# A change to a kernel

A Trainium2 kernel in Tile for eight cores. Each change is traced through the code before it is run; then its result is given, and at the end why.

## The inputs

From the reference program:

~~~python
kernel_name = 'mk_seq_postln_d1_jaxref_r8_218c4b'
~~~

The reference program's inputs, by name, type and shape, before any split over the cores:

~~~text
L0_attn_x: bfloat16 [16, 256, 128]
L0_attn_ln0_w: bfloat16 [128]
L0_attn_ln0_b: bfloat16 [128]
L0_attn_ln1_w: bfloat16 [128]
L0_attn_ln1_b: bfloat16 [128]
L0_attn_ln2_w: bfloat16 [128]
L0_attn_ln2_b: bfloat16 [128]
L0_attn_time_decay: bfloat16 [128]
L0_attn_time_first: bfloat16 [128]
L0_attn_tmk: bfloat16 [128]
L0_attn_tmv: bfloat16 [128]
L0_attn_tmr: bfloat16 [128]
L0_attn_Wk: bfloat16 [128, 128]
L0_attn_Wv: bfloat16 [128, 128]
L0_attn_Wr: bfloat16 [128, 128]
L0_attn_Wo: bfloat16 [128, 128]
L0_attn_cmk: bfloat16 [128]
L0_attn_cmr: bfloat16 [128]
L0_attn_Wfk: bfloat16 [512, 128]
L0_attn_Wfr: bfloat16 [128, 128]
L0_attn_Wfv: bfloat16 [128, 512]
L0_ffn_Ws1: bfloat16 [128, 512]
L0_ffn_bs1: bfloat16 [512]
L0_ffn_Ws2: bfloat16 [256, 128]
L0_ffn_bs2: bfloat16 [128]
L0_ffn_We1: bfloat16 [12, 128, 768]
L0_ffn_be1: bfloat16 [12, 768]
L0_ffn_We2: bfloat16 [12, 384, 128]
L0_ffn_be2: bfloat16 [12, 128]
L0_ffn_Wr: bfloat16 [128, 12]
L0_ffn_br: bfloat16 [12]
~~~

## The kernel

This version passes the check below. Lines that stand in the diff are not repeated here, as marked.

~~~python
# ... lines 1 to 3 stand in the diff
from concourse.libnrt import get_dma_mask_from_physical, logical_to_physical_core_id
F32 = mybir.dt.float32
F32R = mybir.dt.float32r
# ... lines 7 to 18 stand in the diff
    nc = tc.nc
# ... lines 20 to 363 stand in the diff
~~~

## The check

Each version is built for the chip and then run in the instruction-level simulator with its race detector on. The run must end, and the outputs must be finite and agree with the reference within bounds. A version can fail by a data race, a semaphore race, a deadlock, NaN or inf, wrong values, a read of memory that it has not written, or a refusal by the build. The simulator fills memory that was never written with NaN and refuses most reads of bytes that still belong to an earlier tile. Tile gives a tile its slot at its first write; tiles of one tag take their slots in the order in which the code first writes them, while other ready work may be reordered; a deadlock over slots is found when the kernel is built.

## Change 1, to the kernel above

~~~diff
--- before.py
+++ after.py
@@ -1,3 +1,4 @@
+import contextlib
 import concourse.bass as bass
 from concourse import mybir
 from concourse.masks import make_identity
@@ -7,12 +8,11 @@
 BF16 = mybir.dt.bfloat16
 ALU = mybir.AluOpType
 AF = mybir.ActivationFunctionType
-AX = mybir.AxisListType
 ENG = mybir.EngineType
 E = 12
-HR = 384
 EPS = 1e-5
 T = 256
+GRP = 2
 def input_shard_spec():
     return {"L0_attn_x": (("core_a", "core_b", "hbm"), None, None)}
 def kernel(tc, ins, outs):
@@ -20,344 +20,386 @@
     A = lambda n: ins["L0_attn_" + n]
     M = lambda n: ins["L0_ffn_" + n]
     out = outs[0]
-    import contextlib
+    def nosync(later, earlier, why):
+        tc.add_manual_dep(later.ins, earlier.ins.name, mybir.DependencyInfo(mybir.DependencyClass.NoSync, mybir.DependencyReason.DATA), reason=why)
     with contextlib.ExitStack() as st:
         const = st.enter_context(tc.sbuf_pool(name="const", bufs=1))
-        wk = st.enter_context(tc.sbuf_pool(name="wk", bufs=2))
-        gp = st.enter_context(tc.sbuf_pool(name="gp", bufs=3))
+        gp = st.enter_context(tc.sbuf_pool(name="gp", bufs=4))
         dram = st.enter_context(tc.tile_pool(name="dram", bufs=1, space=bass.MemoryType.DRAM))
         ps = st.enter_context(tc.psum_pool(name="ps", bufs=1))
-        recv = const.tile([128, 7, 2, T], BF16, name="recv")
-        nc.gpsimd.memset(recv[:], 0.0)
+        sb = lambda name, shape, dt=F32: const.tile(shape, dt, name=name)
+        recv = [sb(f"recv{s}", [128, 7, T], BF16) for s in range(2)]
+        eps = sb("eps", [128, 1])
+        nc.vector.memset(eps[:], EPS)
+        mhalf = sb("mhalf", [128, 2])
+        nc.vector.memset(mhalf[:], -0.5)
+        warm = sb("warm", [128, 1])
+        nc.scalar.activation(out=warm[:], in_=eps[:], func=AF.Exp)
+        nc.scalar.activation(out=warm[:], in_=eps[:], func=AF.Ln)
         xt = []
         for s in range(2):
-            x = const.tile([128, 2, 128], BF16, name=f"x{s}")
-            nc.sync.dma_start(out=x[:], in_=A("x")[s].rearrange("(j p) c -> p j c", p=128))
+            x = sb(f"x{s}", [128, 2, 128], BF16)
+            nc.sync.dma_start(out=x[:], in_=A("x")[s].rearrange("(p j) c -> p j c", j=2))
             xt.append(x)
-        def bcast_row(name, ap, n, eng):
-            t = const.tile([128, n], BF16, name=name)
-            eng.dma_start(out=t[:], in_=ap[None, :].to_broadcast([128, n]))
-            return t
-        w0b = bcast_row("w0b", A("ln0_w"), 128, nc.scalar)
-        b0b = bcast_row("b0b", A("ln0_b"), 128, nc.scalar)
         def load(name, ap, shape, eng):
-            t = const.tile(shape, BF16, name=name)
+            t = sb(name, shape, BF16)
             eng.dma_start(out=t[:], in_=ap)
             return t
-        cols_names = ["ln1_w", "ln1_b", "tmk", "tmv", "tmr", "time_decay", "time_first", "ln2_w", "ln2_b", "cmk", "cmr"]
-        cols = const.tile([128, len(cols_names)], BF16, name="cols")
+        w0b = load("w0b", A("ln0_w")[None, :].to_broadcast([128, 128]), [128, 128], nc.scalar)
+        b0b = load("b0b", A("ln0_b")[None, :].to_broadcast([128, 128]), [128, 128], nc.scalar)
         Wk = load("Wk", A("Wk")[:, :], [128, 128], nc.sync)
         Wv = load("Wv", A("Wv")[:, :], [128, 128], nc.scalar)
-        Wr = load("Wr", A("Wr")[:, :], [128, 128], nc.sync)
-        for i, n in enumerate(cols_names[:7]):
+        Wr = load("Wr", A("Wr")[:, :], [128, 128], nc.scalar)
+        early = ["tmk", "ln1_w", "ln1_b", "time_decay", "time_first", "tmv", "tmr"]
+        late = ["ln2_w", "ln2_b", "cmk", "cmr"]
+        cols = sb("cols", [128, 11], BF16)
+        for i, n in enumerate(early):
             nc.sync.dma_start(out=cols[:, i : i + 1], in_=A(n)[:, None])
-        w127 = const.tile([E, 768], BF16, name="w127")
-        nc.gpsimd.dma_start(out=w127[:], in_=M("We1")[:, 127, :])
-        ws127 = const.tile([1, 512], BF16, name="ws127")
-        nc.gpsimd.dma_start(out=ws127[:], in_=M("Ws1")[127:128, :])
-        Wo = load("Wo", A("Wo")[:, :], [128, 128], nc.sync)
-        for i, n in enumerate(cols_names[7:]):
-            nc.sync.dma_start(out=cols[:, 7 + i : 8 + i], in_=A(n)[:, None])
-        Wfk = load("Wfk", A("Wfk").rearrange("(b p) c -> p b c", p=128), [128, 4, 128], nc.sync)
-        Wfr = load("Wfr", A("Wfr")[:, :], [128, 128], nc.sync)
-        Wfv = load("Wfv", A("Wfv")[:, :], [128, 512], nc.sync)
-        identf = const.tile([128, 128], F32, name="identf")
+        identf = sb("identf", [128, 128])
         make_identity(nc, identf[:])
-        ident = const.tile([128, 128], BF16, name="ident")
+        ident = sb("ident", [128, 128], BF16)
         nc.vector.tensor_copy(out=ident[:], in_=identf[:])
-        neg = const.tile([E, 768], BF16, name="neg")
-        nc.vector.tensor_scalar_mul(out=neg[:], in0=w127[:], scalar1=-1.0)
-        negs = const.tile([1, 512], BF16, name="negs")
-        nc.vector.tensor_scalar_mul(out=negs[:], in0=ws127[:], scalar1=-1.0)
-        dneg = dram.tile([E, 768], BF16, name="dneg")
-        dnegs = dram.tile([1, 512], BF16, name="dnegs")
-        nc.sync.dma_start(out=dneg[:], in_=neg[:])
-        nc.sync.dma_start(out=dnegs[:], in_=negs[:])
-        Wra = const.tile([128, E], BF16, name="Wra")
-        nc.sync.dma_start(out=Wra[:], in_=M("Wr")[:, :])
-        wrb = const.tile([128, E], BF16, name="wrb")
-        nc.sync.dma_start(out=wrb[:], in_=M("Wr")[127:128, :].to_broadcast([128, E]))
-        nc.vector.tensor_tensor(out=Wra[:], in0=Wra[:], in1=wrb[:], op=ALU.subtract)
-        nc.sync.dma_start(out=Wra[127:128, :], in_=M("br")[None, :])
-        Ws1 = const.tile([128, 512], BF16, name="Ws1")
-        nc.sync.dma_start(out=Ws1[:], in_=dnegs[:].to_broadcast([128, 512]))
-        nc.gpsimd.dma_start(out=Ws1[0:127, :], in_=M("Ws1")[0:127, :], accum_op=ALU.add)
-        nc.sync.dma_start(out=Ws1[127:128, :], in_=M("bs1")[None, :])
-        We1, We2 = [], []
-        Ws2 = load("Ws2", M("Ws2").rearrange("(b p) d -> p b d", p=128), [128, 2, 128], nc.sync)
-        b2 = const.tile([E + 1, 128], BF16, name="b2")
-        nc.sync.dma_start(out=b2[0:E, :], in_=M("be2")[:, :])
-        nc.sync.dma_start(out=b2[E : E + 1, :], in_=M("bs2")[None, :])
-        for e in range(E):
-            t = const.tile([128, 768], BF16, name=f"We1_{e}")
-            nc.sync.dma_start(out=t[:], in_=dneg[e : e + 1, :].to_broadcast([128, 768]))
-            nc.gpsimd.dma_start(out=t[0:127, :], in_=M("We1")[e, 0:127, :], accum_op=ALU.add)
-            nc.sync.dma_start(out=t[127:128, :], in_=M("be1")[e : e + 1, :])
-            We1.append(t)
-            We2.append(load(f"We2_{e}", M("We2")[e].rearrange("(b p) d -> p b d", p=128), [128, 3, 128], nc.sync))
-        colf = const.tile([128, 11], F32, name="colf")
-        C = {n: colf[:, i : i + 1] for i, n in enumerate(cols_names)}
-        nc.vector.tensor_copy(out=colf[:, 0:7], in_=cols[:, 0:7])
-        nc.vector.tensor_copy(out=colf[:, 7:11], in_=cols[:, 7:11])
-        om = const.tile([128, 11], F32, name="om")
-        nc.vector.tensor_scalar(out=om[:, 0:7], in0=cols[:, 0:7], scalar1=-1.0, scalar2=1.0, op0=ALU.mult, op1=ALU.add)
-        nc.vector.tensor_scalar(out=om[:, 7:11], in0=cols[:, 7:11], scalar1=-1.0, scalar2=1.0, op0=ALU.mult, op1=ALU.add)
-        OM = {n: om[:, i : i + 1] for i, n in enumerate(cols_names)}
-        wdec = const.tile([128, 1], F32, name="wdec")
+        w127 = load("w127", M("We1")[:, 127, :], [E, 768], nc.gpsimd)
+        ws127 = load("ws127", M("Ws1")[127:128, :], [1, 512], nc.gpsimd)
+        colf = sb("colf", [128, 11])
+        om = sb("om", [128, 11])
+        C = {n: colf[:, i : i + 1] for i, n in enumerate(early + late)}
+        OM = {n: om[:, i : i + 1] for i, n in enumerate(early + late)}
+        def prep_cols(a, b):
+            nc.vector.tensor_copy(out=colf[:, a:b], in_=cols[:, a:b])
+            nc.vector.tensor_scalar(out=om[:, a:b], in0=cols[:, a:b], scalar1=-1.0, scalar2=1.0, op0=ALU.mult, op1=ALU.add)
+        prep_cols(0, 7)
+        wdec = sb("wdec", [128, 1])
         nc.scalar.activation(out=wdec[:], in_=C["time_decay"], func=AF.Exp)
         nc.vector.tensor_scalar_mul(out=wdec[:], in0=wdec[:], scalar1=-1.0)
-        mhalf = const.tile([128, 2], F32, name="mhalf")
-        nc.vector.memset(mhalf[:], -0.5)
-        pt1 = ps.tile([128, 3, 128], BF16, name="pt1", tag="mm", bufs=3)
-        for i, w in enumerate((Wk, Wv, Wr)):
-            nc.tensor.transpose(pt1[:, i, :], w[:], ident[:])
         AB = {}
-        for i, n in enumerate(("tmk", "tmv", "tmr")):
-            a = const.tile([128, 128], F32R, name=f"A_{n}")
-            b = const.tile([128, 128], F32R, name=f"B_{n}")
-            nc.scalar.activation(out=a[:], in_=pt1[:, i, :], func=AF.Copy, scale=C[n])
-            nc.scalar.activation(out=b[:], in_=pt1[:, i, :], func=AF.Copy, scale=OM[n])
+        for n, w in (("tmk", Wk), ("tmv", Wv), ("tmr", Wr)):
+            pt = ps.tile([128, 128], BF16, name="pw_" + n, tag="m", bufs=2)
+            nc.tensor.transpose(pt[:], w[:], ident[:])
+            a = sb(f"A_{n}", [128, 128], F32R)
+            b = sb(f"B_{n}", [128, 128], F32R)
+            nc.scalar.activation(out=a[:], in_=pt[:], func=AF.Copy, scale=C[n])
+            nc.scalar.activation(out=b[:], in_=pt[:], func=AF.Copy, scale=OM[n])
             AB[n] = (a, b)
-        pt2 = ps.tile([128, 6, 128], BF16, name="pt2", tag="mm", bufs=3)
-        for i in range(4):
-            nc.tensor.transpose(pt2[:, i, :], Wfv[:, i * 128 : (i + 1) * 128], ident[:])
-        nc.tensor.transpose(pt2[:, 4, :], Wo[:], ident[:])
-        nc.tensor.transpose(pt2[:, 5, :], Wfr[:], ident[:])
-        WT = const.tile([128, 5, 128], F32R, name="WT")
-        nc.scalar.activation(out=WT[:], in_=pt2[:, 0:5, :], func=AF.Copy, scale=0.5)
-        frA = const.tile([128, 128], F32R, name="frA")
-        frB = const.tile([128, 128], F32R, name="frB")
-        nc.scalar.activation(out=frA[:], in_=pt2[:, 5, :], func=AF.Copy, scale=C["cmr"])
-        nc.scalar.activation(out=frB[:], in_=pt2[:, 5, :], func=AF.Copy, scale=OM["cmr"])
-        pt3 = ps.tile([128, 4, 128], BF16, name="pt3", tag="mm", bufs=3)
-        for i in range(4):
-            nc.tensor.transpose(pt3[:, i, :], Wfk[:, i, :], ident[:])
-        fkA = const.tile([128, 4, 128], F32R, name="fkA")
-        fkB = const.tile([128, 4, 128], F32R, name="fkB")
-        nc.scalar.activation(out=fkA[:], in_=pt3[:], func=AF.Copy, scale=C["cmk"])
-        nc.scalar.activation(out=fkB[:], in_=pt3[:], func=AF.Copy, scale=OM["cmk"])
-        def ln_stats(src, tag):
-            s6 = wk.tile([128, 2, 6], F32, name="s6", tag="s6" + tag)
-            mv = wk.tile([128, 2, 2], F32, name="mv", tag="mv" + tag)
-            for j in range(2):
-                nc.vector.bn_stats(out=s6[:, j, :], in_=src[:, j, :])
-            for j in range(2):
-                nc.vector.bn_aggr(out=mv[:, j, :], in_=s6[:, j, :])
-            ve = wk.tile([128, 2], F32, name="ve", tag="ve" + tag)
-            nc.vector.tensor_scalar_add(out=ve[:], in0=mv[:, :, 1], scalar1=EPS)
-            r = wk.tile([128, 2], F32, name="r", tag="r" + tag)
-            nc.gpsimd.tensor_tensor(out=r[:], in0=ve[:], in1=mhalf[:], op=ALU.pow)
-            return mv, r
-        def normalize(dst, src, mv, r, eng, n=128):
-            for j in range(2):
-                eng.tensor_scalar(out=dst[:, j, 0:n], in0=src[:, j, 0:n], scalar1=mv[:, j, 0:1], scalar2=r[:, j : j + 1], op0=ALU.subtract, op1=ALU.mult)
-        def to_channels(hn, wname, bname):
-            pt = ps.tile([128, T], F32, name="pt", tag="mm", bufs=3)
-            for j in range(2):
-                nc.tensor.transpose(pt[:, j * 128 : (j + 1) * 128], hn[:, j, :], identf[:])
-            h = wk.tile([128, T + 2], F32R, name="h")
-            nc.vector.memset(h[:, 0:2].bitcast(F32), 0.0)
-            nc.scalar.activation(out=h[:, 2 : T + 2], in_=pt[:], func=AF.Identity, scale=C[wname], bias=C[bname])
-            return h
-        st_y = [None, None]
+        FF = {}
+        def prep_ffn():
+            Wo = load("Wo", A("Wo")[:, :], [128, 128], nc.sync)
+            for i, n in enumerate(late):
+                nc.sync.dma_start(out=cols[:, 7 + i : 8 + i], in_=A(n)[:, None])
+            Wfk = load("Wfk", A("Wfk").rearrange("(b p) c -> p b c", p=128), [128, 4, 128], nc.sync)
+            Wfr = load("Wfr", A("Wfr")[:, :], [128, 128], nc.sync)
+            Wfv = load("Wfv", A("Wfv")[:, :], [128, 512], nc.sync)
+            prep_cols(7, 11)
+            pt2 = ps.tile([128, 6, 128], BF16, name="pt2", tag="m", bufs=2)
+            nc.tensor.transpose(pt2[:, 4, :], Wo[:], ident[:])
+            for i in range(4):
+                nc.tensor.transpose(pt2[:, i, :], Wfv[:, i * 128 : (i + 1) * 128], ident[:])
+            nc.tensor.transpose(pt2[:, 5, :], Wfr[:], ident[:])
+            FF["WT"] = WT = sb("WT", [128, 5, 128], F32R)
+            nc.scalar.copy(out=WT[:], in_=pt2[:, 0:5, :])
+            FF["frA"] = frA = sb("frA", [128, 128], F32R)
+            FF["frB"] = frB = sb("frB", [128, 128], F32R)
+            nc.scalar.activation(out=frA[:], in_=pt2[:, 5, :], func=AF.Copy, scale=C["cmr"])
+            nc.scalar.activation(out=frB[:], in_=pt2[:, 5, :], func=AF.Copy, scale=OM["cmr"])
+            pt3 = ps.tile([128, 4, 128], BF16, name="pt3", tag="m", bufs=2)
+            for i in range(4):
+                nc.tensor.transpose(pt3[:, i, :], Wfk[:, i, :], ident[:])
+            FF["fkA"] = fkA = sb("fkA", [128, 4, 128], F32R)
+            FF["fkB"] = fkB = sb("fkB", [128, 4, 128], F32R)
+            nc.scalar.activation(out=fkA[:], in_=pt3[:], func=AF.Copy, scale=C["cmk"])
+            nc.scalar.activation(out=fkB[:], in_=pt3[:], func=AF.Copy, scale=OM["cmk"])
+        MW = {}
+        def prep_moe():
+            neg = sb("neg", [E, 768], BF16)
+            nc.gpsimd.tensor_scalar_mul(out=neg[:], in0=w127[:], scalar1=-1.0)
+            negs = sb("negs", [1, 512], BF16)
+            nc.gpsimd.tensor_scalar_mul(out=negs[:], in0=ws127[:], scalar1=-1.0)
+            dneg = dram.tile([E, 768], BF16, name="dneg")
+            dnegs = dram.tile([1, 512], BF16, name="dnegs")
+            nc.sync.dma_start(out=dneg[:], in_=neg[:])
+            nc.sync.dma_start(out=dnegs[:], in_=negs[:])
+            Ws1 = sb("Ws1", [128, 512], BF16)
+            nc.sync.dma_start(out=Ws1[0:127, :], in_=dnegs[:].to_broadcast([127, 512]))
+            nc.gpsimd.dma_start(out=Ws1[0:127, :], in_=M("Ws1")[0:127, :], accum_op=ALU.add)
+            nc.sync.dma_start(out=Ws1[127:128, :], in_=M("bs1")[None, :])
+            Wra = sb("Wra", [128, E], BF16)
+            nc.sync.dma_start(out=Wra[:], in_=M("Wr")[:, :])
+            wrb = load("wrb", M("Wr")[127:128, :].to_broadcast([128, E]), [128, E], nc.sync)
+            nc.gpsimd.tensor_tensor(out=Wra[:], in0=Wra[:], in1=wrb[:], op=ALU.subtract)
+            nc.sync.dma_start(out=Wra[127:128, :], in_=M("br")[None, :])
+            Ws2 = load("Ws2", M("Ws2").rearrange("(b p) d -> p b d", p=128), [128, 2, 128], nc.sync)
+            b2 = sb("b2", [E + 1, 128], BF16)
+            nc.sync.dma_start(out=b2[0:E, :], in_=M("be2")[:, :])
+            nc.sync.dma_start(out=b2[E : E + 1, :], in_=M("bs2")[None, :])
+            We1, We2 = [], []
+            for g in range(E // GRP):
+                e0, e1 = g * GRP, (g + 1) * GRP
+                t = sb(f"We1_{g}", [128, GRP, 768], BF16)
+                nc.sync.dma_start(out=t[0:127], in_=dneg[e0:e1, :][None].to_broadcast([127, GRP, 768]))
+                nc.gpsimd.dma_start(out=t[0:127], in_=M("We1")[e0:e1, 0:127, :].rearrange("e d h -> d e h"), accum_op=ALU.add)
+                nc.sync.dma_start(out=t[127:128], in_=M("be1")[e0:e1, :][None])
+                w = load(f"We2_{g}", M("We2")[e0:e1].rearrange("e (b p) d -> p (e b) d", p=128), [128, GRP * 3, 128], nc.sync)
+                for i in range(GRP):
+                    We1.append(t[:, i, :])
+                    We2.append(w[:, 3 * i : 3 * i + 3, :])
+            MW.update(Ws1=Ws1, Wra=Wra, Ws2=Ws2, b2=b2, We1=We1, We2=We2)
+        state = [None, None]
         def attn(s):
+            P = lambda name, shape, dt=F32: ps.tile(shape, dt, name=name, tag=("ga"[P0.pop(0)] if s == 0 else "m"), bufs=2)
+            P0 = [i % 2 for i in range(40)]
+            W = lambda name, shape, dt=F32: sb(f"{name}_{s}", shape, dt)
+            def ln_stats(src, id, act):
+                s6 = W("s6" + id, [128, 2, 6])
+                mv = W("mv" + id, [128, 2, 2])
+                for j in range(2):
+                    nc.vector.bn_stats(out=s6[:, j, :], in_=src[:, j, :])
+                for j in range(2):
+                    nc.vector.bn_aggr(out=mv[:, j, :], in_=s6[:, j, :])
+                r = W("r" + id, [128, 2])
+                if act:
+                    lv = W("lv" + id, [128, 2])
+                    nc.scalar.activation(out=lv[:], in_=mv[:, :, 1], func=AF.Ln, bias=eps[:])
+                    nc.scalar.activation(out=r[:], in_=lv[:], func=AF.Exp, scale=-0.5)
+                else:
+                    ve = W("ve" + id, [128, 2])
+                    nc.vector.tensor_scalar_add(out=ve[:], in0=mv[:, :, 1], scalar1=EPS)
+                    nc.gpsimd.tensor_tensor(out=r[:], in0=ve[:], in1=mhalf[:], op=ALU.pow)
+                return mv, r
+            def normalize(dst, src, mv, r, eng, n=128):
+                for j in range(2):
+                    eng.tensor_scalar(out=dst[:, j, 0:n], in0=src[:, j, 0:n], scalar1=mv[:, j, 0:1], scalar2=r[:, j : j + 1], op0=ALU.subtract, op1=ALU.mult)
+            def to_channels(hn, id, wname, bname):
+                pt = P("pt" + id, [128, 2, 128])
+                for j in range(2):
+                    nc.tensor.transpose(pt[:, j, :], hn[:, j, :], identf[:])
+                h = W("h" + id, [128, T + 2], F32R)
+                nc.vector.memset(h[:, 0:2].bitcast(F32), 0.0)
+                nc.scalar.activation(out=h[:, 2 : T + 2].rearrange("c (p j) -> c j p", j=2), in_=pt[:], func=AF.Identity, scale=C[wname], bias=C[bname])
+                return h
             x = xt[s]
-            mv0, r0 = ln_stats(x, "a")
-            x0 = wk.tile([128, 2, 128], F32, name="x0")
+            mv0, r0 = ln_stats(x, "0", True)
+            x0 = W("x0", [128, 2, 128])
             for j in range(2):
                 nc.vector.scalar_tensor_tensor(out=x0[:, j, :], in0=x[:, j, :], scalar=mv0[:, j, 0:1], in1=w0b[:], op0=ALU.subtract, op1=ALU.mult)
                 nc.vector.scalar_tensor_tensor(out=x0[:, j, :], in0=x0[:, j, :], scalar=r0[:, j : j + 1], in1=b0b[:], op0=ALU.mult, op1=ALU.add)
-            mv1, r1 = ln_stats(x0, "a")
-            hn = wk.tile([128, 2, 128], F32, name="hn")
+            mv1, r1 = ln_stats(x0, "1", True)
+            hn = W("hn", [128, 2, 128])
             normalize(hn, x0, mv1, r1, nc.vector)
-            h = to_channels(hn, "ln1_w", "ln1_b")
-            pk = ps.tile([128, T], F32, name="pk", tag="mm", bufs=3)
-            pvr = ps.tile([128, 2, T], F32, name="pvr", tag="mm", bufs=3)
+            h = to_channels(hn, "1", "ln1_w", "ln1_b")
+            pk = P("pk", [128, T])
+            pvr = P("pvr", [128, 2, T])
             for dst, n in ((pk[:], "tmk"), (pvr[:, 0, :], "tmv"), (pvr[:, 1, :], "tmr")):
                 a, b = AB[n]
                 nc.tensor.matmul(dst, lhsT=a[:], rhs=h[:, 2 : T + 2], start=True, stop=False)
                 nc.tensor.matmul(dst, lhsT=b[:], rhs=h[:, 1 : T + 1], start=False, stop=True)
-            pp = wk.tile([128, T + 1], F32, name="pp")
+            pp = W("pp", [128, T + 1])
             nc.vector.memset(pp[:, 0:1], -1e38)
             nc.vector.tensor_tensor_scan(out=pp[:, 1 : T + 1], data0=wdec[:, 0:1].to_broadcast([128, T]), data1=pk[:], initial=-1e38, op0=ALU.add, op1=ALU.max)
-            d = wk.tile([128, T], F32, name="d")
+            v = W("v", [128, T])
+            nc.scalar.copy(out=v[:], in_=pvr[:, 0, :])
+            er = W("er", [128, T])
+            nc.scalar.activation(out=er[:], in_=pvr[:, 1, :], func=AF.Exp, scale=-1.0)
+            nc.gpsimd.tensor_scalar(out=er[:], in0=er[:], scalar1=1e16, scalar2=1.0, op0=ALU.min, op1=ALU.add)
+            d = W("d", [128, T])
             nc.vector.tensor_tensor(out=d[:], in0=pk[:], in1=pp[:, 0:T], op=ALU.subtract)
-            q = wk.tile([128, 4, T], F32, name="q")
             wd, tf = wdec[:, 0:1], C["time_first"]
+            q = W("q", [128, 4, T])
             nc.vector.tensor_scalar(out=q[:, 0, :], in0=d[:], scalar1=wd, scalar2=0.0, op0=ALU.subtract, op1=ALU.min)
-            nc.vector.tensor_scalar(out=q[:, 2, :], in0=d[:], scalar1=wd, scalar2=0.0, op0=ALU.subtract, op1=ALU.max)
-            nc.vector.tensor_scalar(out=q[:, 1, :], in0=d[:], scalar1=tf, scalar2=0.0, op0=ALU.add, op1=ALU.min)
-            nc.vector.tensor_scalar(out=q[:, 3, :], in0=d[:], scalar1=tf, scalar2=0.0, op0=ALU.add, op1=ALU.max)
-            ex = wk.tile([128, 6, T], F32, name="ex")
-            nc.scalar.activation(out=ex[:, 1:4:2, :], in_=q[:, 0:2, :], func=AF.Exp)
-            xl = nc.scalar.activation(out=ex[:, 4:6, :], in_=q[:, 2:4, :], func=AF.Exp, scale=-1.0)
-            th = wk.tile([128, T], F32, name="th")
-            nc.scalar.activation(out=th[:], in_=pvr[:, 1, :], func=AF.Tanh, scale=0.5)
-            nc.vector.tensor_tensor(out=ex[:, 0:3:2, :], in0=ex[:, 1:4:2, :], in1=pvr[:, 0:1, :].to_broadcast([128, 2, T]), op=ALU.mult)
-            ab = wk.tile([128, 2, T + 1], F32, name="ab")
+            nc.gpsimd.tensor_scalar(out=q[:, 3, :], in0=d[:], scalar1=tf, scalar2=0.0, op0=ALU.add, op1=ALU.max)
+            nc.vector.tensor_scalar(out=q[:, 1, :], in0=d[:], scalar1=wd, scalar2=0.0, op0=ALU.subtract, op1=ALU.max)
+            nc.vector.tensor_scalar(out=q[:, 2, :], in0=d[:], scalar1=tf, scalar2=0.0, op0=ALU.add, op1=ALU.min)
+            ex = W("ex", [128, 4, T])
+            for i, sc in ((0, 1.0), (1, -1.0), (2, 1.0), (3, -1.0)):
+                nc.scalar.activation(out=ex[:, i, :], in_=q[:, i, :], func=AF.Exp, scale=sc)
+            ab = W("ab", [128, 2, T + 1])
             nc.vector.memset(ab[:, :, 0:1], 0.0)
-            for i in range(2):
-                nc.vector.tensor_tensor_scan(out=ab[:, i, 1 : T + 1], data0=ex[:, 4, :], data1=ex[:, i, :], initial=0.0, op0=ALU.mult, op1=ALU.add)
-            nd = wk.tile([128, 2, T], F32, name="nd")
-            nc.vector.tensor_tensor(out=nd[:], in0=ab[:, :, 0:T], in1=ex[:, 5:6, :].to_broadcast([128, 2, T]), op=ALU.mult)
-            nc.vector.tensor_tensor(out=nd[:], in0=nd[:], in1=ex[:, 2:4, :], op=ALU.add)
-            rec = wk.tile([128, T], F32, name="rec")
-            nc.vector.reciprocal(out=rec[:], in_=nd[:, 1, :])
-            nc.vector.scalar_tensor_tensor(out=nd[:, 0, :], in0=th[:], scalar=1.0, in1=nd[:, 0, :], op0=ALU.add, op1=ALU.mult)
-            sat = wk.tile([128, T], F32R, name="sat")
-            nc.vector.tensor_tensor(out=sat[:], in0=nd[:, 0, :], in1=rec[:], op=ALU.mult)
-            po = ps.tile([128, 2, 128], F32, name="po", tag="mm", bufs=3)
-            for j in range(2):
-                nc.tensor.matmul(po[:, j, :], lhsT=sat[:, j * 128 : (j + 1) * 128], rhs=WT[:, 4, :], start=True, stop=True)
-            x1 = wk.tile([128, 2, 128], F32, name="x1")
-            nc.vector.tensor_tensor(out=x1[:], in0=po[:], in1=x0[:], op=ALU.add)
-            xx = wk.tile([128, 2, 128], F32, name="xx")
-            nc.gpsimd.tensor_tensor(out=xx[:], in0=x1[:], in1=x[:], op=ALU.add)
-            mv2, r2 = ln_stats(x1, "a")
-            hn2 = wk.tile([128, 2, 128], F32, name="hn2")
+            ev = W("ev", [128, T])
+            nc.vector.tensor_tensor(out=ev[:], in0=ex[:, 0, :], in1=v[:], op=ALU.mult)
+            nc.vector.tensor_tensor_scan(out=ab[:, 1, 1 : T + 1], data0=ex[:, 1, :], data1=ex[:, 0, :], initial=0.0, op0=ALU.mult, op1=ALU.add)
+            e2v = W("e2v", [128, T])
+            nc.gpsimd.tensor_tensor(out=e2v[:], in0=ex[:, 2, :], in1=v[:], op=ALU.mult)
+            den = W("den", [128, T])
+            nc.vector.tensor_tensor(out=den[:], in0=ab[:, 1, 0:T], in1=ex[:, 3, :], op=ALU.mult)
+            nc.vector.tensor_tensor(out=den[:], in0=den[:], in1=ex[:, 2, :], op=ALU.add)
+            nc.vector.tensor_tensor(out=den[:], in0=den[:], in1=er[:], op=ALU.mult)
+            ld = W("ld", [128, T])
+            nc.scalar.activation(out=ld[:], in_=den[:], func=AF.Ln)
+            rec = W("rec", [128, T])
+            xl = nc.scalar.activation(out=rec[:], in_=ld[:], func=AF.Exp, scale=-1.0)
+            nc.vector.tensor_tensor_scan(out=ab[:, 0, 1 : T + 1], data0=ex[:, 1, :], data1=ev[:], initial=0.0, op0=ALU.mult, op1=ALU.add)
+            num = W("num", [128, T])
+            nc.vector.tensor_tensor(out=num[:], in0=ab[:, 0, 0:T], in1=ex[:, 3, :], op=ALU.mult)
+            nc.vector.tensor_tensor(out=num[:], in0=num[:], in1=e2v[:], op=ALU.add)
+            sat = W("sat", [128, 2, 128], F32R)
+            nc.vector.tensor_tensor(out=sat[:].rearrange("c j p -> c p j"), in0=num[:].rearrange("c (p j) -> c p j", j=2), in1=rec[:].rearrange("c (p j) -> c p j", j=2), op=ALU.mult)
+            if s == 0:
+                prep_ffn()
+            WT = FF["WT"]
+            x1 = P("x1", [128, 2, 128])
+            for j in range(2):
+                nc.tensor.matmul(x1[:, j, :], lhsT=identf[:], rhs=x0[:, j, :], start=j == 0, stop=False, skip_group_check=True)
+            for j in range(2):
+                nc.tensor.matmul(x1[:, j, :], lhsT=sat[:, j, :], rhs=WT[:, 4, :], start=False, stop=j == 1, skip_group_check=True)
+            mv2, r2 = ln_stats(x1, "2", s == 0)
+            hn2 = W("hn2", [128, 2, 128])
             normalize(hn2, x1, mv2, r2, nc.vector)
-            h2 = to_channels(hn2, "ln2_w", "ln2_b")
-            kf = wk.tile([128, 4, T], F32R, name="kf")
-            rl = wk.tile([128, 4, T], F32, name="rl")
+            xx = W("xx", [128, 2, 128])
+            nc.vector.tensor_tensor(out=xx[:], in0=x1[:], in1=x[:], op=ALU.add)
+            h2 = to_channels(hn2, "2", "ln2_w", "ln2_b")
+            jp = lambda ap: ap.rearrange("c (p j) -> c j p", j=2)
+            kf = W("kf", [128, 4, T], F32R)
+            rl = W("rl", [128, 4, T])
             for hb in range(2):
-                pf = ps.tile([128, 2, T], F32, name="pf", tag="mm", bufs=3)
+                pf = P(f"pf{hb}", [128, 2, T])
                 for i in range(2):
                     b = hb * 2 + i
-                    nc.tensor.matmul(pf[:, i, :], lhsT=fkA[:, b, :], rhs=h2[:, 2 : T + 2], start=True, stop=False)
-                    nc.tensor.matmul(pf[:, i, :], lhsT=fkB[:, b, :], rhs=h2[:, 1 : T + 1], start=False, stop=True)
+                    nc.tensor.matmul(pf[:, i, :], lhsT=FF["fkA"][:, b, :], rhs=jp(h2[:, 2 : T + 2]), start=True, stop=False)
+                    nc.tensor.matmul(pf[:, i, :], lhsT=FF["fkB"][:, b, :], rhs=jp(h2[:, 1 : T + 1]), start=False, stop=True)
                 nc.scalar.activation(out=rl[:, hb * 2 : hb * 2 + 2, :], in_=pf[:], func=AF.Relu)
                 nc.vector.tensor_tensor(out=kf[:, hb * 2 : hb * 2 + 2, :], in0=pf[:], in1=rl[:, hb * 2 : hb * 2 + 2, :], op=ALU.mult)
-            prr = ps.tile([128, 2, 128], F32, name="prr", tag="mm", bufs=3)
-            for j in range(2):
-                nc.tensor.matmul(prr[:, j, :], lhsT=h2[:, 2 + j * 128 : 2 + (j + 1) * 128], rhs=frA[:], start=True, stop=False)
-                nc.tensor.matmul(prr[:, j, :], lhsT=h2[:, 1 + j * 128 : 1 + (j + 1) * 128], rhs=frB[:], start=False, stop=True)
-            th2 = wk.tile([128, 2, 128], F32, name="th2")
-            nc.scalar.activation(out=th2[:], in_=prr[:], func=AF.Tanh, scale=0.5)
-            pkv = ps.tile([128, 2, 128], F32, name="pkv", tag="mm", bufs=3)
+            prr = P("prr", [128, 2, 128])
+            for j in range(2):
+                nc.tensor.matmul(prr[:, j, :], lhsT=h2[:, 2 + j : T + 2 : 2], rhs=FF["frA"][:], start=True, stop=False)
+                nc.tensor.matmul(prr[:, j, :], lhsT=h2[:, 1 + j : T + 1 : 2], rhs=FF["frB"][:], start=False, stop=True)
+            sg = W("sg", [128, 2, 128])
+            if s == 0:
+                nc.scalar.activation(out=sg[:], in_=prr[:], func=AF.Exp, scale=-1.0)
+                nc.gpsimd.tensor_scalar(out=sg[:], in0=sg[:], scalar1=1e16, scalar2=1.0, op0=ALU.min, op1=ALU.add)
+                nc.scalar.activation(out=sg[:], in_=sg[:], func=AF.Ln)
+                nc.scalar.activation(out=sg[:], in_=sg[:], func=AF.Exp, scale=-1.0)
+            else:
+                nc.scalar.activation(out=sg[:], in_=prr[:], func=AF.Tanh, scale=0.5)
+                nc.gpsimd.tensor_scalar(out=sg[:], in0=sg[:], scalar1=0.5, scalar2=0.5, op0=ALU.mult, op1=ALU.add)
+            pkv = P("pkv", [128, 2, 128])
             for j in range(2):
                 for b in range(4):
                     nc.tensor.matmul(pkv[:, j, :], lhsT=kf[:, b, j * 128 : (j + 1) * 128], rhs=WT[:, b, :], start=b == 0, stop=b == 3)
-            sm = wk.tile([128, 2, 128], F32, name="sm")
-            nc.vector.scalar_tensor_tensor(out=sm[:], in0=th2[:], scalar=1.0, in1=pkv[:], op0=ALU.add, op1=ALU.mult)
+            sm = W("sm", [128, 2, 128])
+            nc.vector.tensor_tensor(out=sm[:], in0=pkv[:], in1=sg[:], op=ALU.mult)
             nc.vector.tensor_tensor(out=sm[:], in0=sm[:], in1=xx[:], op=ALU.add)
-            mv3, r3 = ln_stats(sm, "a")
-            ya = wk.tile([128, 2, 128], BF16, name="ya")
+            mv3, r3 = ln_stats(sm, "3", s == 0)
+            ya = W("ya", [128, 2, 128], BF16)
             nc.gpsimd.memset(ya[:, :, 127:128], 1.0)
             normalize(ya, sm, mv3, r3, nc.vector, 127)
-            yr = wk.tile([128, 2, 128], F32, name="yr")
+            if s == 0:
+                prep_moe()
+            pyt = P("pyt", [128, T], BF16)
+            for j in range(2):
+                nc.tensor.transpose(pyt[:, j * 128 : (j + 1) * 128], ya[:, j, :], ident[:])
+            yT = W("yT", [128, T], BF16)
+            nc.scalar.copy(out=yT[:], in_=pyt[:])
+            pl = P("pl", [128, 2, E])
+            for j in range(2):
+                nc.tensor.matmul(pl[:, j, :], lhsT=yT[:, j * 128 : (j + 1) * 128], rhs=MW["Wra"][:], start=True, stop=True)
+            m8 = W("m8", [128, 2, 8])
+            for j in range(2):
+                nc.vector.max(out=m8[:, j, :], in_=pl[:, j, :])
+            s12 = W("s12", [128, 2, 1])
+            nc.vector.tensor_tensor(out=s12[:], in0=m8[:, :, 0:1], in1=m8[:, :, 1:2], op=ALU.add)
+            z = W("z", [128, 2, E])
+            nc.vector.scalar_tensor_tensor(out=z[:], in0=pl[:], scalar=2.0, in1=s12[:].to_broadcast([128, 2, E]), op0=ALU.mult, op1=ALU.subtract)
+            tz = W("tz", [128, 2, E])
+            t1 = nc.scalar.activation(out=tz[:], in_=z[:], func=AF.Tanh, scale=1.0 / 3.0)
+            ge = W("ge", [128, 2, E])
+            for j in range(2):
+                nc.vector.tensor_scalar(out=ge[:, j, :], in0=pl[:, j, :], scalar1=m8[:, j, 1:2], scalar2=0.5, op0=ALU.is_ge, op1=ALU.mult)
+            w13 = W("w13", [128, 2, E + 1], BF16)
+            nc.gpsimd.memset(w13[:, :, E : E + 1], 1.0)
+            nc.vector.scalar_tensor_tensor(out=w13[:, :, 0:E], in0=tz[:], scalar=1.0, in1=ge[:], op0=ALU.add, op1=ALU.mult)
+            pwt = P("pwt", [E + 1, T], BF16)
+            for j in range(2):
+                nc.tensor.transpose(pwt[:, j * 128 : (j + 1) * 128], w13[:, j, :], ident[:])
+            wT = W("wT", [E + 1, T], BF16)
+            nc.vector.tensor_copy(out=wT[:], in_=pwt[:])
+            dw = dram.tile([E, T], BF16, name=f"dw{s}")
+            nc.sync.dma_start(out=dw[:], in_=wT[0:E, :])
+            wbc = W("wbc", [128, E, T], BF16)
+            nc.sync.dma_start(out=wbc[:], in_=dw[:][None].to_broadcast([128, E, T]))
+            yr = W("yr", [128, 2, 128])
             normalize(yr, sm, mv3, r3, nc.gpsimd)
-            pyt = ps.tile([128, T], BF16, name="pyt", tag="mm", bufs=3)
-            for j in range(2):
-                nc.tensor.transpose(pyt[:, j * 128 : (j + 1) * 128], ya[:, j, :], ident[:])
-            yT = wk.tile([128, T], BF16, name="yT")
-            nc.scalar.copy(out=yT[:], in_=pyt[:])
-            pl = ps.tile([128, 2, E], F32, name="pl", tag="mm", bufs=3)
-            for j in range(2):
-                nc.tensor.matmul(pl[:, j, :], lhsT=yT[:, j * 128 : (j + 1) * 128], rhs=Wra[:], start=True, stop=True)
-            lg = wk.tile([128, 2, E], F32, name="lg")
-            nc.vector.tensor_copy(out=lg[:], in_=pl[:])
-            m8 = wk.tile([128, 2, 8], F32, name="m8")
-            for j in range(2):
-                nc.vector.max(out=m8[:, j, :], in_=lg[:, j, :])
-            dm = wk.tile([128, 2], F32, name="dm")
-            nc.vector.tensor_tensor(out=dm[:], in0=m8[:, :, 0], in1=m8[:, :, 1], op=ALU.subtract)
-            tw = wk.tile([128, 2], F32, name="tw")
-            nc.scalar.activation(out=tw[:], in_=dm[:], func=AF.Tanh, scale=0.5 / 1.5)
-            w12 = wk.tile([128, 2, 2], F32, name="w12")
-            nc.vector.tensor_scalar(out=w12[:, 0, :], in0=tw[:], scalar1=0.5, scalar2=0.5, op0=ALU.mult, op1=ALU.add)
-            nc.vector.tensor_scalar(out=w12[:, 1, :], in0=tw[:], scalar1=-0.5, scalar2=0.5, op0=ALU.mult, op1=ALU.add)
-            wa = wk.tile([128, 2, E], F32, name="wa")
-            wb = wk.tile([128, 2, E], F32, name="wb")
-            for j in range(2):
-                nc.vector.tensor_scalar(out=wa[:, j, :], in0=lg[:, j, :], scalar1=m8[:, j, 0:1], scalar2=w12[:, 0, j : j + 1], op0=ALU.is_equal, op1=ALU.mult)
-                nc.vector.tensor_scalar(out=wb[:, j, :], in0=lg[:, j, :], scalar1=m8[:, j, 1:2], scalar2=w12[:, 1, j : j + 1], op0=ALU.is_equal, op1=ALU.mult)
-            w13 = wk.tile([128, 2, E + 1], BF16, name="w13")
-            nc.gpsimd.memset(w13[:, :, E : E + 1], 1.0)
-            nc.vector.tensor_tensor(out=w13[:, :, 0:E], in0=wa[:], in1=wb[:], op=ALU.add)
-            pwt = ps.tile([E + 1, T], BF16, name="pwt", tag="mm", bufs=3)
-            for j in range(2):
-                nc.tensor.transpose(pwt[:, j * 128 : (j + 1) * 128], w13[:, j, :], ident[:])
-            wT = wk.tile([E + 1, T], BF16, name="wT")
-            nc.vector.tensor_copy(out=wT[:], in_=pwt[:])
-            st_y[s] = dict(yT=yT, yr=yr, w13=w13, wT=wT, xl=xl)
-        def moe(s, after):
-            y = st_y[s]
-            yT, w13 = y["yT"], y["w13"]
-            acc = ps.tile([128, 2, 128], F32, name="acc", tag="acc", bufs=1)
-            for j in range(2):
-                nc.tensor.matmul(acc[:, j, :], lhsT=y["wT"][:, j * 128 : (j + 1) * 128], rhs=b2[:], start=j == 0, stop=False, skip_group_check=True)
-            blocks = [(-1, b) for b in range(2)]
-            for e in range(E):
-                blocks += [(e, b) for b in range(3)]
+            state[s] = dict(yT=yT, yr=yr, w13=w13, wT=wT, wbc=wbc, xl=xl, t1=t1)
+        def moe(s):
+            y = state[s]
+            yT = y["yT"]
+            acc = ps.tile([128, 2, 128], F32, name=f"acc{s}", tag="acc", bufs=2)
+            for j in range(2):
+                nc.tensor.matmul(acc[:, j, :], lhsT=y["wT"][:, j * 128 : (j + 1) * 128], rhs=MW["b2"][:], start=j == 0, stop=False, skip_group_check=True)
+            blocks = [(-1, b) for b in range(2)] + [(e, b) for e in range(E) for b in range(3)]
             xs = {}
             def need_xs(p):
-                if p in xs:
-                    return
-                pw = ps.tile([128, 2, 2, 128], F32, name="pw", tag="mm", bufs=3)
-                for i in range(2):
-                    for j in range(2):
-                        nc.tensor.matmul(pw[:, i, j, :], lhsT=w13[:, j, 2 * p + i : 2 * p + i + 1].to_broadcast([128, 128]), rhs=ident[:], start=True, stop=True)
-                t = gp.tile([128, 2, T], BF16, name="xs")
-                nc.vector.tensor_tensor(out=t[:], in0=pw[:].rearrange("p a b c -> p a (b c)"), in1=yT[:, None, :].to_broadcast([128, 2, T]), op=ALU.mult)
-                xs[p] = t
+                if p not in xs:
+                    t = sb(f"xs{s}_{p}", [128, 2, T], BF16)
+                    eng = nc.vector if p == 0 else nc.gpsimd
+                    eng.tensor_tensor(out=t[:], in0=y["wbc"][:, 2 * p : 2 * p + 2, :], in1=yT[:, None, :].to_broadcast([128, 2, T]), op=ALU.mult)
+                    xs[p] = t
+                return xs[p]
             n_units = len(blocks) // 2
             for u in range(n_units):
                 blk = blocks[2 * u : 2 * u + 2]
                 pg = ps.tile([128, 2, T], F32, name="pg", tag="g", bufs=2)
                 pa = ps.tile([128, 2, T], F32, name="pa", tag="a", bufs=2)
                 for i, (e, b) in enumerate(blk):
-                    W, half = (Ws1, 256) if e < 0 else (We1[e], 384)
+                    W, half = (MW["Ws1"], 256) if e < 0 else (MW["We1"][e], 384)
                     nc.tensor.matmul(pg[:, i, :], lhsT=W[:, half + b * 128 : half + (b + 1) * 128], rhs=yT[:], start=True, stop=True)
                 for i, (e, b) in enumerate(blk):
-                    if e >= 0:
-                        need_xs(e // 2)
-                    W = Ws1 if e < 0 else We1[e]
-                    rhs = yT[:] if e < 0 else xs[e // 2][:, e % 2, :]
+                    W = MW["Ws1"] if e < 0 else MW["We1"][e]
+                    rhs = yT[:] if e < 0 else need_xs(e // 2)[:, e % 2, :]
                     nc.tensor.matmul(pa[:, i, :], lhsT=W[:, b * 128 : (b + 1) * 128], rhs=rhs, start=True, stop=True)
-                gl = gp.tile([128, 2, T], BF16, name="gl")
+                gl = gp.tile([128, 2, T], BF16, name="gl", bufs=8)
                 g = nc.scalar.activation(out=gl[:], in_=pg[:], func=AF.Gelu)
-                if u == 0 and after is not None:
-                    tc.add_manual_dep(g.ins, after.ins.name, mybir.DependencyInfo(mybir.DependencyClass.NoSync, mybir.DependencyReason.DATA), reason="act tables")
+                if u == 0 and s == 0:
+                    nosync(g, state[1]["xl"], "activation tables")
                 act = gp.tile([128, 2, T], BF16, name="act")
                 nc.vector.tensor_tensor(out=act[:], in0=pa[:], in1=gl[:], op=ALU.mult)
+                if u == 4:
+                    for j in range(2):
+                        nc.tensor.matmul(acc[:, j, :], lhsT=identf[:], rhs=y["yr"][:, j, :], start=False, stop=False, skip_group_check=True)
                 last = u == n_units - 1
                 for i, (e, b) in enumerate(blk):
-                    W2 = Ws2[:, b, :] if e < 0 else We2[e][:, b, :]
+                    W2 = MW["Ws2"][:, b, :] if e < 0 else MW["We2"][e][:, b, :]
                     for j in range(2):
                         nc.tensor.matmul(acc[:, j, :], lhsT=act[:, i, j * 128 : (j + 1) * 128], rhs=W2, start=False, stop=last and i == 1, skip_group_check=True)
-            s2 = wk.tile([128, 2, 128], F32, name="s2")
-            nc.vector.tensor_tensor(out=s2[:], in0=acc[:], in1=y["yr"][:], op=ALU.add)
-            mv, r = ln_stats(s2, "f")
-            o = const.tile([128, 2, 128], BF16, name=f"o{s}")
-            normalize(o, s2, mv, r, nc.vector)
+            s6 = sb(f"fs6_{s}", [128, 2, 6])
+            mv = sb(f"fmv_{s}", [128, 2, 2])
+            for j in range(2):
+                nc.vector.bn_stats(out=s6[:, j, :], in_=acc[:, j, :])
+            for j in range(2):
+                nc.vector.bn_aggr(out=mv[:, j, :], in_=s6[:, j, :])
+            ve = sb(f"fve_{s}", [128, 2])
+            nc.vector.tensor_scalar_add(out=ve[:], in0=mv[:, :, 1], scalar1=EPS)
+            r = sb(f"fr_{s}", [128, 2])
+            nc.gpsimd.tensor_tensor(out=r[:], in0=ve[:], in1=mhalf[:], op=ALU.pow)
+            o = sb(f"o{s}", [128, 2, 128], BF16)
+            for j in range(2):
+                nc.vector.tensor_scalar(out=o[:, j, :], in0=acc[:, j, :], scalar1=mv[:, j, 0:1], scalar2=r[:, j : j + 1], op0=ALU.subtract, op1=ALU.mult)
             return o
         def root_mask(arm, rank):
             base = arm.logical - arm.logical % 8
             src = logical_to_physical_core_id(base + rank, arm.node_id_4)
             dst = logical_to_physical_core_id(base, arm.node_id_4)
             return get_dma_mask_from_physical(src, dst)
-        ov = out.rearrange("(r s) (j p) c -> r s p j c", s=2, p=128)
+        ov = out.rearrange("(r s) (p j) c -> s p r (j c)", s=2, j=2)
         attn(0)
         attn(1)
-        with tc.collective(replica_groups=[list(range(8))], shared_outs=[recv[:]], sems=2) as cc:
+        nosync(state[0]["t1"], state[1]["xl"], "activation tables")
+        with tc.collective(replica_groups=[list(range(8))], shared_outs=[r[:] for r in recv], sems=2) as cc:
             for s in range(2):
-                o = moe(s, st_y[1]["xl"] if s == 0 else None)
-                nc.sync.dma_start(out=ov[0, s], in_=o[:])
+                o = moe(s)
+                flat = o[:].rearrange("p j c -> p (j c)")
+                nc.sync.dma_start(out=ov[s, :, 0, :], in_=flat)
                 for arm in tc.SwitchCoreId([ENG.Pool], n=128):
                     rank = arm.logical % 8
                     root_phys = logical_to_physical_core_id(arm.logical - rank, arm.node_id_4)
                     if rank == 0:
-                        cc.wait_entry_barrier(synchronizes=[recv[:, :, s, :]])
-                        cc.wait_inc(cc.sems[s], sum(root_mask(arm, r).bit_count() for r in range(1, 8)), acquire=[recv[:, :, s, :]])
+                        cc.wait_entry_barrier(synchronizes=[recv[s][:]])
+                        cc.wait_inc(cc.sems[s], sum(root_mask(arm, r).bit_count() for r in range(1, 8)), acquire=[recv[s][:]])
                     else:
-                        mask = root_mask(arm, rank)
                         cc.remote_dma(
-                            recv[:, rank - 1, s, :],
-                            o[:].rearrange("p j c -> p (j c)"),
+                            recv[s][:, rank - 1, :],
+                            flat,
                             remote_sem=cc.sems[s],
                             pid=root_phys % 8,
                             routing_id=arm.pa.rid,
-                            dma_engine_mask=mask,
+                            dma_engine_mask=root_mask(arm, rank),
                         )
-                for rk in range(1, 8):
-                    nc.sync.dma_start(out=ov[rk, s], in_=recv[:, rk - 1, s, :].rearrange("p (j c) -> p j c", j=2))
+                nc.sync.dma_start(out=ov[s, :, 1:8, :], in_=recv[s][:])
~~~

### Trace

1. Hunks in order.
- Header: `contextlib` import moves, `AX` and `HR` go, `GRP = 2` comes.
- Setup: one `recv` with `nc.gpsimd.memset(recv[:], 0.0)` becomes two `recv{s}` tiles `[128, 7, T]` with no memset. The `wk` pool goes and `const` tiles come through `sb`. Tokens are loaded as `(p j)`.
- `prep_ffn`, `prep_moe`: weight preparation moves into `attn(0)`; experts are grouped by two.
- `attn`: PSUM tags g/a for s=0 and m for s=1; sigmoid and reciprocal by Exp/Ln; residual added on TensorE into `x1`; new gating; `dw`/`wbc` broadcast through DRAM.
- `moe`: `acc` has two buffers, `xs` comes from `wbc`, `yr` is added by matmul.
- Collective: per-s `recv`, new `ov` layout, one store of `[128, 7, 256]`.

2. Names and duplicates. Do removed names survive? `AX`, `HR` and `wk` have no use in the printed new lines. `W` gives `x0_0` while the input tile is `x0`; `s60_0` and `s61_0` differ; `fr_0` and `frA` differ. No `const` name is given to two tiles, so bufs=1 makes no tile wait on another.

3. PSUM space. Tags m, g, a and acc each have 2 buffers, and the largest tile is `[128, 2, 256]` fp32 = 2048 bytes. That is 8 banks of 2 KiB, which the Trainium skill's PSUM page gives as the whole. It fits exactly.

4. SBUF space. Large items per partition: `We1` 6 x 3072 = 18432, `We2` 9216, `wbc` 2 x 6144, `xs` 12 x 1024, `recv` 7168, `gp` 12288, about 40 KiB of `attn` tiles for each s, and about 25 KiB of weights. The sum is near 175 KiB, well below 208 KiB.

5. Can slots deadlock? Tag m goes `pw_tmk`, `pw_tmv`, `pw_tmr`, `pt2`, `pt3`, then s=1's `pt1`, `pk`, `pvr`, `x1`, `pt2`, `pf0`, `pf1`, `prr`, `pkv`, `pyt`, `pl`, `pwt`. `x1` needs a slot that `pk` or `pvr` holds: `pk`'s is freed by the scan and `d`, `pvr`'s by the copy and the Exp. `pf0` needs the slot of `x1` or of `pt2`; that of `x1` is freed by `hn2` and `xx`, both before `kf`. `pwt` needs the slot of `pyt` or of `pl`; that of `pyt` is freed by the copy into `yT`. For s=0 the names alternate over four slots, so reuse is farther away. The expert loop takes g and a only after these. No slot waits on a successor.

6. The manual edge `nosync(state[0]["t1"], state[1]["xl"], ...)` points at an instruction traced later. Does `xl` of s=1 depend on `t1` of s=0? Its inputs run from `xt[1]`, `AB` and tag m; the m predecessors are `pt2` and `pt3`, read by ScalarE copies traced before `t1`. `prep_ffn` does not use the gating. Thus no cycle. The `g` edge of unit 0 also points to `xl`, which is free.

7. Attention order. Loading `(p j)` makes the token 2p+j. `h` is written through `"c (p j) -> c j p"`, so the columns stand in time order for the shift. `sat` is written back to j, p order, and `x1[:, j, :]` meets `x0[:, j, :]`. The strided `h2[:, 2 + j : T + 2 : 2]` gives 128 columns for j=0 (2 to 256) and j=1 (3 to 257); the shifted form runs 1 to 255 and 2 to 256. Order agrees.

8. Arithmetic. `er` = 1 + exp(-r) multiplies `den`, so 1/(den*er) includes the sigmoid; `WT` accordingly loses its 0.5 scale, and `sg` is a full sigmoid on both branches. `q` slots: 0 and 2 are the min forms, 1 and 3 the max forms with scale -1, matching `ex` 0..3 in the scans and products. Gating: for the top logit z = l1-l2, for the second -(l1-l2), and 0.5(1+tanh(z/3)) equals the former `w12`. These agree.

9. Accumulation in `x1`: four matmuls, only j=0 of the first pair has `start`. The PSUM page says a first matmul clears the whole bank's bits and later ones overwrite where clear. So j=1 overwrites, then the `sat` products add. `acc` has the same shape, with the `yr` matmul at u=4 adding between `start` and `stop`. One PE queue keeps the order. Holds.

10. Operands. GpSimd takes `d`, `er`, `ex`, `v`, `sm`, `wbc`, `yT`: all SBUF. VectorE instructions on PSUM have one PSUM tensor each (`x1` with `x`, `pkv` with `sg`, `pl` with `s12`, `acc` with column scalars). The moving operand `jp(h2[...])` has shape `[128, 2, 128]` against an output of 256 columns: the same count, and whether the builder compares ranks is not printed.

11. Weights. `t[0:127]` is filled from `dneg`, accumulated from `We1`, and `t[127:128]` takes `be1`; tracked writes order the first two, and the third touches another partition. `Wra`, `b2` and `Ws1` are complete before use, since `prep_moe` is called before `pl`. `cols` 7 to 10 are loaded before `prep_cols(7, 11)`, while `prep_cols(0, 7)` reads only the early columns.

12. `dw` is written from `wT[0:E, :]` and broadcast into `wbc`; both are tiles, so the second DMA waits on the first. The column order j*128+p equals that of `yT`. `o` and `ov` both use p, j. Good.

13. The removed memset. Who writes `recv[s]` before `nc.sync.dma_start(out=ov[s, :, 1:8, :], in_=recv[s][:])`? On rank 0, seven remote writes fill slots 0 to 6, and `wait_inc(..., acquire=[recv[s][:]])` orders the read. On rank 3 the `remote_dma` goes to the root; nothing writes its own `recv`, yet the store is outside the switch and reads never-written bytes for that core's `out` rows. In the earlier code those rows were zeros, so they could not agree with a full result; that version passes, which implies only the root's rows are compared. Whether the copy by itself is refused is not settled by the lines. This stays open.

14. Weighing. The arithmetic, slots and orders close. The riskiest access is the non-root store of `recv[s]`: on the root, which assembles the result, it is closed by `acquire=[recv[s][:]]`; on the others it reads never-written bytes that no compute instruction uses. The forecast is a pass, with NaN or an unwritten read as the main alternative.

Verdict before the run: it passes the check (chance of passing: 60 in 100).

### Result

The version produced NaN or inf.

~~~text
concourse.bass_interp.WorkerFailure: Worker process crashed during simulation: 1 (exit code 1), 2 (exit code 1), 3 (exit code 1), 4 (exit code 1), 5 (exit code 1), 6 (exit code 1), 7 (exit code 1), 8 (exit code 1)
Worker 1 raised bass_rust.NonfiniteError: dt.float32@pvr_207_set+256:[[512, 128], [1, 256]]_acted has 1 nonfinite elements, 0.0030517578125%
(The other workers' errors are in this exception's `raised`, and on stderr.)
~~~

## Trying a fix

Worker 1 reports one nonfinite element in the activated view of `pvr` at offset 256, shape 128 by 256: 1 of 32768 is the printed 0.0030517578125%. That view is `pvr[:, 1, :]`, read by the new Exp with `scale=-1.0` into `er`. A logit below about -88.7 overflows fp32 there; the 1e16 minimum on GpSimd follows too late. The replaced Tanh saturated. The argument must be bounded before Exp, on VectorE, since GpSimd cannot read PSUM. The Exp of `prr` into `sg` repeats the slip and gets the same bound. Separately, the change dropped the memset of `recv`, so the store after the switch reads never-written bytes on every non-root core, against the check's rule on unwritten reads; that line is restored.

~~~diff
--- before.py
+++ after.py
@@ -30,4 +30,6 @@
         sb = lambda name, shape, dt=F32: const.tile(shape, dt, name=name)
         recv = [sb(f"recv{s}", [128, 7, T], BF16) for s in range(2)]
+        for r in recv:
+            nc.gpsimd.memset(r[:], 0.0)
         eps = sb("eps", [128, 1])
         nc.vector.memset(eps[:], EPS)
@@ -199,5 +201,6 @@
             nc.scalar.copy(out=v[:], in_=pvr[:, 0, :])
             er = W("er", [128, T])
-            nc.scalar.activation(out=er[:], in_=pvr[:, 1, :], func=AF.Exp, scale=-1.0)
+            nc.vector.tensor_scalar(out=er[:], in0=pvr[:, 1, :], scalar1=-36.0, scalar2=-1.0, op0=ALU.max, op1=ALU.mult)
+            nc.scalar.activation(out=er[:], in_=er[:], func=AF.Exp)
             nc.gpsimd.tensor_scalar(out=er[:], in0=er[:], scalar1=1e16, scalar2=1.0, op0=ALU.min, op1=ALU.add)
             d = W("d", [128, T])
@@ -264,5 +267,6 @@
             sg = W("sg", [128, 2, 128])
             if s == 0:
-                nc.scalar.activation(out=sg[:], in_=prr[:], func=AF.Exp, scale=-1.0)
+                nc.vector.tensor_scalar(out=sg[:], in0=prr[:], scalar1=-36.0, scalar2=-1.0, op0=ALU.max, op1=ALU.mult)
+                nc.scalar.activation(out=sg[:], in_=sg[:], func=AF.Exp)
                 nc.gpsimd.tensor_scalar(out=sg[:], in0=sg[:], scalar1=1e16, scalar2=1.0, op0=ALU.min, op1=ALU.add)
                 nc.scalar.activation(out=sg[:], in_=sg[:], func=AF.Ln)
~~~

Both sigmoid exponentials now stay at or below exp(36), about 4.3e15, so the later sums, Ln and Exp remain finite, and the gate changes only where it is already near zero. The clamps add no tile and no PSUM slot. `tc.collective` lists both `recv` tiles in `shared_outs`, which orders the memsets before the remote writes, as in the passing version. What remains is a fault further on, in the new gating, accumulation or collective, that the early crash hid. Chance of passing: 73 in 100.

The patched version passed the check.

The run confirms that the patch cures the overflow for the check's inputs; it was not run on a chip. The clamps mainly satisfy the check on the intermediate: the `ALU.min` that was already there bounds the value before it is used, so the gate stays practically zero with or without them. Each of the two changed Exp lines now waits for one more VectorE instruction, and the Exp/Ln chain is kept. The first text's "must be bounded before Exp, on VectorE" is too narrow: ScalarE reads PSUM too and could bound it. The two memsets were never run apart from the clamps, so their need is not proven.

## Why change 1 failed

The check tests each activation's own result, not only what reaches `out`. The message shows this rule: the view that it names is marked `_acted`. A bound in the following instruction therefore comes too late. Which `s` the view belonged to is not printed. Before the change, `AF.Tanh` protected these lines, because its result is bounded for every input.

On a chip only the checker objects: the code's `ALU.min` turns an inf into 1e16 before any other instruction uses it, and the sigmoid there is practically zero either way.

The trace in hindsight. Step 8 went wrong. It took "`er` = 1 + exp(-r) multiplies `den`" and closed with "These agree", an identity that holds in exact arithmetic; the range of the intermediate before the clamp was never asked. It also passed over `1e16` altogether.

The printed code gave the warning: the `ALU.min` in the line after `AF.Exp` shows that very large values were expected.

Step 14 repeated the error of step 8 when it said that the arithmetic closes. It named NaN as the main alternative, but by way of `recv`, not by this activation, and called that store the riskiest access. Step 13's concern is not what the printed error names.

To carry over. When a bounded function such as Tanh is replaced by an Exp chain, bound the argument before the exponential unless its range is known to be safe, because a check on intermediates sees the Exp's output before a clamp in the following instruction.
